# Expert outputs scattered straight to token order: routing columns carried in dispatched rows, per-tile indirect stores, and dense reads in the final sums

A Trainium2 kernel in Tile, reviewed for correctness before it was run.

## The reference

~~~python
import numpy as np
import jax
import jax.numpy as jnp
def _softmax(x, axis=-1):
    return jax.nn.softmax(x, axis=axis)
def _gelu(x):
    return jax.nn.gelu(x, approximate=True)
def _silu(x):
    return jax.nn.silu(x)
def _sigmoid(x):
    return jax.nn.sigmoid(x)
def _layernorm(x, axis=-1, eps=1e-05):
    m = jnp.mean(x, axis=axis, keepdims=True)
    v = jnp.var(x, axis=axis, keepdims=True)
    return (x - m) / jnp.sqrt(v + eps)
def _scatter_add(tgt, idx, src, axis=0):
    return tgt.at[idx].add(src)
def _segment_sum(src, seg, n):
    return jax.ops.segment_sum(src, seg, n)
kernel_name = 'mk_seq_preln_d1_jaxref_r8_1b1e2f'
def setup_inputs(seed: int=0):
    np.random.seed(seed)
    _w = jnp.asarray
    def _L0_attn_setup():
        import jax, jax.numpy as jnp
        import numpy as np
        B, T, D = (2, 256, 128)
        H = 16
        HD = D // H
        key = jax.random.key(seed)
        ks = jax.random.split(key, 6)
        s = D ** (-0.5)
        x = jax.random.normal(ks[0], (B, T, D), dtype=jnp.float32)
        Wq = jax.random.normal(ks[1], (D, D), dtype=jnp.float32) * s
        Wk = jax.random.normal(ks[2], (D, D), dtype=jnp.float32) * s
        Wv = jax.random.normal(ks[3], (D, D), dtype=jnp.float32) * s
        Wo = jax.random.normal(ks[4], (D, D), dtype=jnp.float32) * s
        bo = jnp.zeros((D,), dtype=jnp.float32)
        return {'x': x, 'Wq': Wq, 'Wk': Wk, 'Wv': Wv, 'Wo': Wo, 'bo': bo}
    _L0_attn_in = _L0_attn_setup()
    def _L0_ffn_setup():
        import jax, jax.numpy as jnp
        import numpy as np
        TEMPERATURE = 1.0
        TOPK = 2
        key = jax.random.key(seed)
        ks = jax.random.split(key, 6)
        S, B, H, F, E = (256, 4, 128, 512, 8)
        x = jax.random.normal(ks[0], (S, B, H), dtype=jnp.float32)
        gate_w = jax.random.normal(ks[1], (E, H), dtype=jnp.float32) * (1.0 / np.sqrt(H))
        w1 = jax.random.normal(ks[2], (E, H, F), dtype=jnp.float32) * (1.0 / np.sqrt(H))
        b1 = jnp.zeros((E, F), dtype=jnp.float32)
        w2 = jax.random.normal(ks[3], (E, F, H), dtype=jnp.float32) * (1.0 / np.sqrt(F))
        b2 = jnp.zeros((E, H), dtype=jnp.float32)
        return {'x': x, 'gate_w': gate_w, 'w1': w1, 'b1': b1, 'w2': w2, 'b2': b2}
    _L0_ffn_in = _L0_ffn_setup()
    _d = {'L0_attn_x': _L0_attn_in['x'], 'L0_attn_Wq': _L0_attn_in['Wq'], 'L0_attn_Wk': _L0_attn_in['Wk'], 'L0_attn_Wv': _L0_attn_in['Wv'], 'L0_attn_Wo': _L0_attn_in['Wo'], 'L0_attn_bo': _L0_attn_in['bo'], 'L0_ffn_gate_w': _L0_ffn_in['gate_w'], 'L0_ffn_w1': _L0_ffn_in['w1'], 'L0_ffn_b1': _L0_ffn_in['b1'], 'L0_ffn_w2': _L0_ffn_in['w2'], 'L0_ffn_b2': _L0_ffn_in['b2']}
    _x0 = _d['L0_attn_x']
    _d['L0_attn_x'] = jax.random.normal(jax.random.fold_in(jax.random.key(seed), 1), (8, 512, 128), dtype=_x0.dtype)
    del _x0
    return _d
def reference(L0_attn_x, L0_attn_Wq, L0_attn_Wk, L0_attn_Wv, L0_attn_Wo, L0_attn_bo, L0_ffn_gate_w, L0_ffn_w1, L0_ffn_b1, L0_ffn_w2, L0_ffn_b2):
    def _L0_attn_ref(x, Wq, Wk, Wv, Wo, bo):
        import jax, jax.numpy as jnp
        import numpy as np
        B, T, D = (2, 256, 128)
        H = 16
        HD = D // H
        b, t, _ = x.shape
        scale = HD ** (-0.5)
        q = (x @ Wq).reshape(b, t, H, HD)
        k = (x @ Wk).reshape(b, t, H, HD)
        v = (x @ Wv).reshape(b, t, H, HD)
        s = jnp.einsum('bqhd,bkhd->bhqk', q * scale, k)
        causal = jnp.tril(jnp.ones((t, t), dtype=bool))
        s = jnp.where(causal[None, None], s, -jnp.inf)
        p = jax.nn.softmax(s, axis=-1)
        o = jnp.einsum('bhqk,bkhd->bqhd', p, v).reshape(b, t, H * HD)
        return o @ Wo + bo
    def _L0_ffn_ref(x, gate_w, w1, b1, w2, b2):
        import jax, jax.numpy as jnp
        import numpy as np
        TEMPERATURE = 1.0
        TOPK = 2
        s, b, h = x.shape
        x_flat = x.reshape(s * b, h)
        logits = x_flat @ gate_w.T
        probs = jax.nn.softmax(logits / TEMPERATURE, axis=-1)
        topk_probs, topk_idx = jax.lax.top_k(probs, TOPK)
        hidden = jax.nn.relu(jnp.einsum('th,ehf->tef', x_flat, w1) + b1[None])
        all_out = jnp.einsum('tef,efh->teh', hidden, w2) + b2[None]
        gathered = jnp.take_along_axis(all_out, topk_idx[:, :, None], axis=1)
        y_flat = jnp.sum(gathered * topk_probs[:, :, None], axis=1)
        return y_flat.reshape(s, b, h)
    x = L0_attn_x
    x = x + _L0_attn_ref(_layernorm(x, axis=-1), L0_attn_Wq, L0_attn_Wk, L0_attn_Wv, L0_attn_Wo, L0_attn_bo)
    x = x + _L0_ffn_ref(_layernorm(x, axis=-1), L0_ffn_gate_w, L0_ffn_w1, L0_ffn_b1, L0_ffn_w2, L0_ffn_b2)
    return x
_drawn_inputs = setup_inputs
def setup_inputs(seed=0):
    import zlib
    import numpy as np
    out = dict(_drawn_inputs(seed))
    spreads = {'L0_attn_bo': (0.0, 0.1), 'L0_ffn_b1': (0.0, 0.274), 'L0_ffn_b2': (0.0, 0.1)}
    factors = {}
    for name, (base, spread) in spreads.items():
        noise = np.random.default_rng([zlib.crc32(name.encode()), seed]).standard_normal(out[name].shape)
        drawn = base * np.exp(spread * noise) if base else spread * noise
        out[name] = jnp.asarray(drawn.astype(out[name].dtype))
    for name, factor in factors.items():
        out[name] = (out[name] * factor).astype(out[name].dtype)
    return out
~~~

## The kernel before

This version passed the check below.

Parts that the change does not touch are left out, as marked.

~~~python
from contextlib import ExitStack
import concourse.bass as bass
import concourse.tile as tile
from concourse import mybir
from concourse.bass import ts
from concourse.masks import make_identity, make_causal_mask
from concourse._compat import with_exitstack
F32 = mybir.dt.float32
I32 = mybir.dt.int32
BF16 = mybir.dt.bfloat16
AF = mybir.ActivationFunctionType
ALU = mybir.AluOpType
AX = mybir.AxisListType
PSUM = bass.MemoryType.PSUM
DRAM = bass.MemoryType.DRAM
P = 128
EPS = 1e-5
NEG = -1e30
@with_exitstack
def preln_attn_moe(ctx: ExitStack, tc: tile.TileContext, x, wq, wk, wv, wo, bo,
                   gate_w, w1, b1, w2, b2, out):
    nc = tc.nc
    V = nc.vector
    B, T, D = x.shape
    E, _, F = w1.shape
    H, HD = 16, 8
    NT = T // P
    G, HG = 4, 4
    NP = H // 2
    FC = F // P
    SCALE = HD ** -0.5
    KS = 72
    LEAD = 0.55
    WARM = 40
    XB = 4
    S_UNITS = (
# ... lines 37 to 40 left out
    T_UNITS = (
# ... lines 42 to 44 left out
    )
    GROUPS = ((0, 1, 2, 3), (4, 5, 6), (7,))
    def tiles_of(n):
        return (2 * n * T + E * (P - 1)) // P
    MAXT = max(tiles_of(len(g)) for g in GROUPS)
    WROW = F + FC
    const = ctx.enter_context(tc.tile_pool(name="const", bufs=1))
    work = ctx.enter_context(tc.tile_pool(name="work", bufs=2))
    small = ctx.enter_context(tc.tile_pool(name="small", bufs=2))
    dram = ctx.enter_context(tc.tile_pool(name="dram", bufs=2, space=DRAM))
    slots = ctx.enter_context(tc.tile_pool(name="slots", bufs=1, space=DRAM))
    ps_sc = ctx.enter_context(tc.tile_pool(name="ps_sc", bufs=4, space=PSUM))
    ps_mm = ctx.enter_context(tc.tile_pool(name="ps_mm", bufs=3, space=PSUM))
    ps_o = ctx.enter_context(tc.tile_pool(name="ps_o", bufs=1, space=PSUM))
    def load_x(b):
        t = const.tile([P, NT, D], F32, tag=f"x{b}", name=f"x_{b}")
        nc.sync.dma_start(out=t, in_=x[b].rearrange("(c p) d -> p c d", p=P))
        return t
    xt = {0: load_x(0)}
    def load_w(w, name):
        t = const.tile([P, D], F32, tag=name, name=name)
        nc.sync.dma_start(out=t, in_=w)
        return t
    wq_sb, wk_sb = load_w(wq, "wq_sb"), load_w(wk, "wk_sb")
    wv_sb, wo_sb = load_w(wv, "wv_sb"), load_w(wo, "wo_sb")
    bo_sb = const.tile([P, D], F32, tag="bo", name="bo_sb")
    nc.sync.dma_start(out=bo_sb, in_=bo.partition_broadcast(P))
    xt[1] = load_x(1)
    ident = const.tile([P, P], F32, tag="ident", name="ident")
    make_identity(nc, ident)
    ident_bf = const.tile([P, P], BF16, tag="identbf", name="ident_bf")
    nc.vector.tensor_copy(ident_bf, ident)
    mask = const.tile([P, P], F32, tag="mask", name="mask")
    make_causal_mask(nc, mask, mask_val=NEG)
    mask_bf = const.tile([P, 2, P], BF16, tag="maskbf", name="mask_bf")
    for k in range(2):
        nc.vector.tensor_copy(mask_bf[:, k, :], mask)
    mhalf = const.tile([P, NT], F32, tag="mhalf", name="mhalf")
    nc.gpsimd.memset(mhalf, -0.5)
    ones = const.tile([P, E], F32, tag="ones", name="ones")
    nc.vector.memset(ones, 1.0)
    rev = const.tile([P, NT, E], F32, tag="rev", name="rev")
    VC = HD + 1
    q2_buf, k2_buf, va_buf, pm_buf = [], [], [], []
    ones_bf = const.tile([P, P], BF16, tag="onesbf", name="ones_bf")
    nc.gpsimd.memset(ones_bf, 1.0)
    zeros = const.tile([P, P], F32, tag="zeros", name="zeros")
    nc.gpsimd.memset(zeros, 0.0)
    def packed_buffers(k):
        q2 = const.tile([P, H, T], BF16, tag=f"q2{k}", name=f"q2{k}")
        k2 = const.tile([P, H, T], BF16, tag=f"k2{k}", name=f"k2{k}")
        nc.sync.dma_start(out=k2[KS : KS + 2], in_=ones_bf)
        q2_buf.append(q2)
        k2_buf.append(k2)
        va = const.tile([P, NT, H, VC], F32, tag=f"va{k}", name=f"va{k}")
        nc.gpsimd.memset(va[:, :, :, HD:], 1.0)
        va_buf.append(va)
        pm = const.tile([P, HG, 4, 4], F32, tag=f"pm{k}", name=f"pm{k}")
        nc.gpsimd.memset(pm, NEG)
        pm_buf.append(pm)
    packed_buffers(0)
    def mm_tile(name):
        return ps_mm.tile([P, T], F32, tag="mm", name=name)
    lower_bf = const.tile([P, P], BF16, tag="lowerbf", name="lower_bf")
    number = const.tile([1, MAXT, E], F32, tag="number", name="number")
    gwT = const.tile([P, E], F32, tag="gwT", name="gwT")
    b1T = const.tile([P, E, FC], F32, tag="b1T", name="b1T")
    wrows = slots.tile([E, P, WROW], F32, tag="wrows", name="wrows")
    w2_sb = const.tile([P, FC * E * D], F32, tag="w2", name="w2_sb")
    b2_sb = const.tile([3, E * D], BF16, tag="b2", name="b2_sb")
    xs, ys = [], []
    for k, g in enumerate(GROUPS):
        n = tiles_of(len(g))
        xs.append(slots.tile([n * P, D], F32, tag=f"xs{k}", name=f"xs{k}"))
        ys.append(slots.tile([n * P, D], F32, tag=f"ys{k}", name=f"ys{k}"))
    def setup():
        yield -0.95
        packed_buffers(1)
        yield -0.5
        nc.gpsimd.memset(lower_bf, 1.0)
        nc.gpsimd.affine_select(
            out=lower_bf, in_=lower_bf, pattern=[[1, P]], compare_op=ALU.is_gt,
            fill=0.0, base=0, channel_multiplier=-1,
        )
        nc.gpsimd.iota(
            number, pattern=[[1, MAXT], [0, E]], base=0, channel_multiplier=0,
            allow_small_or_imprecise_dtypes=True,
        )
        for e in range(E):
            nc.gpsimd.memset(rev[:, :, e : e + 1], float(E - e))
        gw_raw = const.tile([E, D], F32, tag="gwraw", name="gw_raw")
        nc.sync.dma_start(out=gw_raw, in_=gate_w)
        b1_raw = const.tile([E * FC, P], F32, tag="b1raw", name="b1_raw")
        nc.sync.dma_start(out=b1_raw, in_=b1.rearrange("e (c f) -> (e c) f", f=P))
        b2_raw = const.tile([E, D], F32, tag="b2raw", name="b2_raw")
        nc.sync.dma_start(out=b2_raw, in_=b2)
        yield 0.4
        for dst, src, n in ((gwT, gw_raw, E), (b1T, b1_raw, E * FC)):
            pt = mm_tile(f"setup_{dst.name}")
            nc.tensor.transpose(pt[:, :n], src, ident[:n, :n])
            nc.vector.tensor_copy(
                dst if n == E else dst.rearrange("p e c -> p (e c)"), pt[:, :n]
            )
        yield 0.5
        nc.sync.dma_start(
            out=wrows[:, :, F:].rearrange("e p c -> p e c"), in_=b1T
        )
        left = b2_raw
        for l in range(3):
            part = const.tile([E, D], BF16, tag=f"b2p{l}", name=f"b2p{l}")
            V.tensor_copy(part, left)
            nc.sync.dma_start(out=b2_sb[l : l + 1], in_=part)
            if l < 2:
                rest = const.tile([E, D], F32, tag=f"b2r{l}", name=f"b2r{l}")
                V.tensor_tensor(rest, left, part, ALU.subtract)
                left = rest
        pieces = []
        for e in range(E):
            pieces.append((wrows[e, :, 0:F], w1[e]))
            pieces.append((
                w2_sb.rearrange("p (c e h) -> p c e h", c=FC, e=E)[:, :, e],
                w2[e].rearrange("(c p) h -> p c h", p=P),
            ))
        for k in range(len(GROUPS)):
            n = xs[k].shape[0] // P
            for c in range(0, n, 4):
                m = min(4, n - c)
                pieces.append((
                    xs[k].rearrange("(c p) d -> p c d", p=P)[:, c : c + m],
                    zeros.unsqueeze(1).to_broadcast([P, m, D]),
                ))
        for n, (dst, src) in enumerate(pieces):
            yield 0.6 + 0.085 * n
            nc.sync.dma_start(out=dst, in_=src)
    def layernorm_T(src, name, t):
        stats = small.tile([P, NT, 6], F32, tag="stats", name=f"stats_{name}")
        mv = small.tile([P, NT, 2], F32, tag="mv", name=f"mv_{name}")
        for c in range(NT):
            nc.vector.bn_stats(stats[:, c, :], src[:, c, :])
            nc.vector.bn_aggr(mv[:, c, :], stats[:, c, :])
        rstd = small.tile([P, NT], F32, tag="rstd", name=f"rstd_{name}")
        ve = small.tile([P, NT], F32, tag="ve", name=f"ve_{name}")
        nc.vector.tensor_scalar(ve, mv[:, :, 1], EPS, None, ALU.add)
        nc.gpsimd.tensor_tensor(rstd, ve, mhalf, ALU.pow)
        yield t[0]
        xn = work.tile(
            [P, NT, D], F32, tag=f"xn{name[0]}", name=f"xn_{name}",
            bufs=1 if name[0] == "a" else XB,
        )
        for c in range(NT):
            nc.vector.tensor_scalar(
                xn[:, c, :], src[:, c, :], mv[:, c, 0:1], rstd[:, c : c + 1],
                ALU.subtract, ALU.mult,
            )
        yield t[1]
        pt = mm_tile(f"xnTp_{name}")
        for c in range(NT):
            nc.tensor.transpose(pt[:, ts(c, P)], xn[:, c, :], ident)
        xnT = work.tile([P, T], F32, tag=f"xnT{name[0]}", name=f"xnT_{name}", bufs=1)
        nc.scalar.copy(xnT, pt)
        return xn, xnT
    packed, shifted, attended, added = set(), set(), set(), set()
    def project():
        by_fours = []
        for n, w in (("wq4", wq_sb), ("wk4", wk_sb)):
            w4 = const.tile([P, D], F32, tag=n, name=n)
# ... lines 211 to 213 left out
            )
            by_fours.append(w4)
        for b in range(B):
            yield b - 1.8
            if 0 < b < B - 1:
                xt[b + 1] = load_x(b + 1)
            yield b - 1.60
            _, xnT = yield from layernorm_T(xt[b], f"a{b}", (b - 1.49, b - 1.42))
            yield b - 1.36
            if b == 0:
                q_parts = slots.tile([G, 5, HD, HG, T], BF16, tag="qparts", name="qparts_0")
                k_parts = slots.tile([G, 3, HD, HG, T], BF16, tag="kparts", name="kparts_0")
            else:
                q_parts = dram.tile([5, HD, H, T], BF16, tag="qparts", name=f"qparts_{b}")
                k_parts = dram.tile([3, HD, H, T], BF16, tag="kparts", name=f"kparts_{b}")
            part, rest, pq = {}, {}, {}
            def dense(s, w):
                pq[s] = mm_tile(f"pq_{b}_{s}")
                if b == 0:
                    w = by_fours[s]
                nc.tensor.matmul(pq[s], lhsT=w, rhs=xnT, start=True, stop=True)
                part[s] = work.tile([P, 3, T], BF16, tag="part", name=f"part_{b}_{s}")
                nc.scalar.copy(part[s][:, 0, :], pq[s])
            def first_rest(s):
                rest[s] = work.tile([P, T], F32, tag="rest", name=f"rest_{b}_{s}")
                nc.vector.tensor_tensor(rest[s], pq[s], part[s][:, 0, :], ALU.subtract)
            def last_parts(s):
                nc.scalar.copy(part[s][:, 1, :], rest[s])
                (nc.vector if b == 0 and s == 1 else nc.gpsimd).tensor_tensor(
                    part[s][:, 2, :], rest[s], part[s][:, 1, :], ALU.subtract
                )
            queue = (nc.sync, nc.scalar if b == 0 else nc.sync)
            def to_dram(s, dst, places):
                for c, place in places:
                    queue[s].dma_start(
                        out=dst[place].rearrange("d h t -> h d t"),
                        in_=part[s][:, c, :],
                    )
            def all_to_dram(s, dst, g):
                for m, at in ((3, 0), (2, 3))[: 2 - s]:
                    queue[s].dma_start(
                        out=dst[g, at : at + m].rearrange("c d h t -> (d h) c t"),
                        in_=part[s][ts(g, HG * HD), 0:m, :],
                    )
            def pack(s, g=None):
                dst, src = ((q2_buf, q_parts), (k2_buf, k_parts))[s]
                n = slice(0, H) if g is None else slice(HG * g, HG * g + HG)
                for r in range(3):
                    o = r if s == 0 else 0
                    queue[s].dma_start(
                        out=dst[b % 2][24 * r : 24 * r + 24, n],
                        in_=(src if g is None else src[g])[o : o + 3].rearrange(
                            "c d h t -> (c d) h t"
                        ),
# ... lines 268 to 279 left out
            if b > 0:
# ... lines 281 to 283 left out
                to_dram(1, k_parts, k_slots)
            else:
                for g in range(G + 1):
                    if g < G:
# ... lines 288 to 292 left out
                yield b - 1.18
            nc.gpsimd.tensor_tensor(
                xt[b], xt[b], bo_sb.unsqueeze(1).to_broadcast([P, NT, D]), ALU.add
            )
# ... lines 297 to 322 left out
    def shifts():
        late = []
        def transposed(b, g, nh):
# ... lines 326 to 329 left out
            nmT = small.tile([32, P], BF16, tag="nmT", name=f"nmT_{b}_{g}")
            nc.scalar.copy(nmT, pt[:32, :P])
            late.append(lambda: rows(b, g, nmT))
        def rows(b, g, nmT):
            for l in range(2):
                (nc.scalar if b == 0 else nc.sync).dma_start(
# ... lines 336 to 339 left out
        for b in range(B):
            for g in range(G):
# ... lines 342 to 346 left out
                for pr in range(2):
                    n = 2 * g + pr
                    for i, unit in enumerate(S_UNITS):
                        yield t0 + (3 * pr + i) / 24
                        for v, bank in enumerate(unit):
                            ps = ps_sc.tile(
# ... lines 353 to 381 left out
                nm = small.tile([P, 2, 2, NT], F32, tag="nm", name=f"nm_{b}_{g}")
# ... lines 383 to 388 left out
                nh = small.tile([P, 2, 2, 2, NT], BF16, tag="nh", name=f"nh_{b}_{g}")
# ... lines 390 to 397 left out
    def in_order(ins):
        for last in (selects[0], indirect[0]):
            if last is not None:
                tc.add_manual_dep(
# ... lines 402 to 408 left out
    def attend():
        products, late, on = [], [], {}
        po = ps_o.tile([P, T], F32, tag="po", name="po")
        V.memset(po, 0.0)
        def go_on():
# ... lines 414 to 417 left out
            for step in ready:
                step()
        def at_cols(pt, unit, u, at, W):
            v = u if len(unit) == 2 else 0
            return pt[:, v, at : at + W]
        def product(b, g, pts, unit, first, last):
            va = va_buf[b % 2]
            for j in sorted({j for bank in unit for _, j, _ in bank}):
                W = T - j * P
# ... lines 427 to 438 left out
            if last:
                ob = work.tile([P, T], F32, tag="ob", name=f"ob_{b}_{g}", bufs=1)
# ... lines 441 to 444 left out
        def divide(b, ob, g):
            if g == 0:
                on[b] = work.tile([P, NT, D], F32, tag="on", name=f"on_{b}", bufs=1)
# ... lines 448 to 451 left out
            rd = small.tile([P, NT * HG], F32, tag="rd", name=f"rd_{b}_{g}")
# ... lines 453 to 463 left out
        def out_T(b):
# ... lines 465 to 467 left out
            oT = work.tile([P, T], F32, tag="oT", name=f"oT_{b}", bufs=1)
# ... lines 469 to 480 left out
        for b in range(B):
            for g in range(G):
# ... lines 483 to 485 left out
                for i, unit in enumerate(T_UNITS):
                    pts = []
                    for pr in range(2):
                        yield b + g / G + (2 * i + pr + 0.5) / 24
                        n = 2 * g + pr
                        pt = work.tile(
                            [P, 2, T], F32, tag="pt", name=f"pt_{b}_{n}_{i}", bufs=6
                        )
                        for v, bank in enumerate(unit):
                            ps = ps_sc.tile(
# ... lines 496 to 525 left out
    gate = const.tile([P, B, 2, NT], F32, tag="gate", name="gate")
    pick = const.tile([P, B, 2, NT * E], F32, tag="pick", name="pick")
    rank = const.tile([P, B, NT * E], F32, tag="rank", name="rank")
    xn2, carry, slot, owner, begin, scatters = {}, {}, {}, {}, {}, {}
    def route():
        for b in range(B):
            group = next(g for g in GROUPS if b in g)
            now = [b + 1.24]
            def soon(step=0.03 if b == B - 1 else 0.035):
                now[0] += step
                return now[0]
# ... lines 537 to 547 left out
            def t8(tag, dtype=F32):
                return small.tile([P, NT, E], dtype, tag=tag, name=f"{tag}_{b}", bufs=1)
            def t1(tag):
                return small.tile([P, NT], F32, tag=tag, name=f"{tag}_{b}", bufs=1)
# ... lines 552 to 561 left out
            sm = t1("sm")
            V.tensor_reduce(sm, ex, AX.X, ALU.add)
            rs = t1("rs")
            V.reciprocal(rs, sm)
            pb = t8("pb")
            V.tensor_tensor(pb, ex, wide(rs), ALU.mult)
            left = pb
            for k in range(2):
                m = gate[:, b, k, :]
                V.tensor_reduce(m, left, AX.X, ALU.max)
                eq = t8(f"eq{k}")
                V.tensor_tensor(eq, left, wide(m), ALU.is_equal)
                V.tensor_tensor(eq, eq, rev, ALU.mult)
                km = t1(f"km{k}")
                V.tensor_reduce(km, eq, AX.X, ALU.max)
                f = pick[:, b, k, :].rearrange("p (c e) -> p c e", e=E)
                V.tensor_tensor(f, eq, wide(km), ALU.is_equal)
                if k == 0:
                    left = t8("left")
                    V.scalar_tensor_tensor(left, f, -2.0, pb, ALU.mult, ALU.add)
                yield soon()
            sel = t8("sel", BF16)
            V.tensor_tensor(
                sel.rearrange("p c e -> p (c e)"), pick[:, b, 0, :], pick[:, b, 1, :],
                ALU.add,
            )
            before = small.tile([P, NT + 1, E], BF16, tag="before", name=f"before_{b}")
            if b == group[0]:
                V.memset(before[:, 0, :], 0.0)
            else:
                V.tensor_copy(before[:, 0, :], carry[b - 1])
            for c in range(NT):
                V.tensor_tensor(
                    before[:, c + 1, :], before[:, c, :], sel[:, c, :], ALU.add
                )
            carry[b] = before[:, NT, :]
            yield soon()
            pr = mm_tile(f"pr_{b}")
            nc.tensor.matmul(
                pr[:, : NT * E], lhsT=lower_bf, rhs=sel.rearrange("p c e -> p (c e)"),
                start=True, stop=False,
            )
            nc.tensor.matmul(
                pr[:, : NT * E], lhsT=ones_bf,
                rhs=before[:, 0:NT, :].rearrange("p c e -> p (c e)"), start=False,
                stop=True,
            )
            V.tensor_copy(rank[:, b, :], pr[:, : NT * E])
            if b == group[-1]:
                yield soon()
                yield from dispatch(GROUPS.index(group), soon)
    def dispatch(k, soon):
        group = GROUPS[k]
        b0, n = group[0], len(group)
        nt = tiles_of(n)
        pc = mm_tile(f"pc_{k}")
        nc.tensor.matmul(
            pc[:, :E], lhsT=ones_bf, rhs=carry[group[-1]], start=True, stop=True
        )
        def row(tag, dtype=F32):
            return small.tile([P, E], dtype, tag=tag, name=f"{tag}_{k}", bufs=1)
        up = row("up", I32)
        V.tensor_scalar(up, pc[:, :E], float(P - 1), None, ALU.add)
        V.tensor_scalar(up, up, 7, None, ALU.arith_shift_right)
        tiles = row("tiles")
        V.tensor_copy(tiles, up)
        ends = row("ends")
        V.tensor_tensor_scan(ends, ones, tiles, 0.0, ALU.mult, ALU.add)
        first = row("first")
        V.tensor_tensor(first, ends, tiles, ALU.subtract)
        V.tensor_scalar(first, first, float(P), None, ALU.mult)
        at = small.tile([P, n * NT, E], F32, tag="at", name=f"at_{k}", bufs=1)
        V.tensor_tensor(
            at, rank[:, b0 : b0 + n, :].rearrange("p b (c e) -> p (b c) e", e=E),
            first.unsqueeze(1).to_broadcast([P, n * NT, E]), ALU.add,
        )
        slot[k] = small.tile([P, 2, n * NT], I32, tag="slot", name=f"slot_{k}", bufs=len(GROUPS))
        yield soon()
        for j in range(2):
            mine = small.tile(
                [P, n * NT, E], F32, tag="mine", name=f"mine_{k}_{j}", bufs=1
            )
            V.tensor_tensor(
                mine.rearrange("p (b c) e -> p b (c e)", b=n),
                at.rearrange("p (b c) e -> p b (c e)", b=n),
                pick[:, b0 : b0 + n, j, :], ALU.mult,
            )
            place = small.tile(
                [P, n * NT], F32, tag="place", name=f"place_{k}_{j}", bufs=1
            )
            V.tensor_reduce(place, mine, AX.X, ALU.add)
            V.tensor_copy(slot[k][:, j, :], place)
        yield soon()
        past = small.tile([1, nt, E], F32, tag="past", name=f"past_{k}", bufs=1)
        V.tensor_tensor(
            past, ends[0:1].unsqueeze(1).to_broadcast([1, nt, E]), number[:, :nt, :],
            ALU.is_le,
        )
        own = small.tile([1, nt], F32, tag="own", name=f"own_{k}", bufs=1)
        V.tensor_reduce(own, past, AX.X, ALU.add)
        owner[k] = small.tile([1, nt], I32, tag="owner", name=f"owner_{k}", bufs=len(GROUPS))
        V.tensor_scalar(owner[k], own, float(E - 1), None, ALU.min)
        begin[k] = small.tile([1, nt], I32, tag="begin", name=f"begin_{k}", bufs=len(GROUPS))
        V.tensor_scalar(begin[k], own, float(E - 1), float(D), ALU.min, ALU.mult)
        t = soon((0.09, 0.044, 0.037)[k])
        lanes.append([t, 100 + k, scatter(k, t)])
    def scatter(k, t):
        b0, n = GROUPS[k][0], len(GROUPS[k])
        sent = []
        for i in range(n * NT):
            if i > 0:
                t += (0.09, 0.044, 0.037)[k]
                yield t
            for j in range(2):
                ins = nc.gpsimd.indirect_dma_start(
                    out=xs[k],
                    out_offset=bass.IndirectOffsetOnAxis(
                        ap=slot[k][:, j, i : i + 1], axis=0
                    ),
                    in_=xn2[b0 + i // NT][:, i % NT, :], in_offset=None,
                )
                in_order(ins)
                for other in sent:
                    tc.declare_no_dep(
                        ins.ins, other, reason="every token and choice has its own slot"
                    )
                sent.append(ins.ins)
        scatters[k] = sent
    tiled = set()
    def when(k, i):
        t0, pace = TILES_AT[k]
        return t0 + pace * i
    def experts():
        tiles = [(k, i) for k, g in enumerate(GROUPS) for i in range(tiles_of(len(g)))]
        wt, yo, at, xg = {}, {}, {}, {}
        spare_q = q2_buf[0].rearrange("p h t -> p (h t)").bitcast(F32)
        spare_k = k2_buf[0].rearrange("p h t -> p (h t)").bitcast(F32)
        WTS, XGS = H * T // 2 // WROW, H * T // 2 // (4 * D)
        fetched = [0, 0]
        def ahead(k):
            return 3 if k == 0 else WTS - 1
        def behind(k):
            return 1 if k == 0 else 2
        def fetch_to(n):
            while fetched[0] < min(n, len(tiles)):
                k, i = tiles[fetched[0]]
                if k not in owner:
                    return
                e = nc.sync.value_load(owner[k][0:1, i : i + 1], min_val=0, max_val=E - 1)
                if k == 0:
                    wt[k, i] = work.tile(
                        [P, WROW], F32, tag="wt", name=f"wt_{k}_{i}", bufs=4
                    )
                else:
                    wt[k, i] = spare_q[:, ts(fetched[1] % WTS, WROW)]
                    fetched[1] += 1
                fetched[0] += 1
                nc.sync.dma_start(
                    out=wt[k, i],
                    in_=wrows[bass.ds(e, 1)].rearrange("o p w -> p (o w)"),
                )
        def quad(k, i):
            first = i - i % 4
            return first, min(4, tiles_of(len(GROUPS[k])) - first)
        def rows(first, m):
            return slice(first * P, (first + m) * P)
        def second(k, i, hT):
            first, m = quad(k, i)
            if i == first:
                yo[k, first] = work.tile([P, 4, D], F32, tag="yo", name=f"yo_{k}_{i}")
            py = mm_tile(f"py_{k}_{i}")[:, :D]
            nc.tensor.matmul(
                py, lhsT=ones_bf[0:3, :], rhs=b2_sb[:, bass.ds(at[k, i], D)],
                start=True, stop=False,
            )
            for c in range(FC):
                nc.tensor.matmul(
                    py, lhsT=hT[:, c, :], rhs=w2_sb[:, bass.ds(at[k, i] + c * E * D, D)],
                    start=False, stop=(c == FC - 1),
                )
            if k == 0:
                nc.vector.tensor_copy(yo[k, first][:, i - first, :], py)
            else:
                nc.scalar.copy(yo[k, first][:, i - first, :], py)
        def store(k, i):
            first, m = quad(k, i)
            if i == first + m - 1:
                nc.sync.dma_start(
                    out=ys[k][rows(first, m)].rearrange("(a p) h -> p a h", p=P),
                    in_=yo[k, first][:, :m, :],
                )
                if i == tiles_of(len(GROUPS[k])) - 1:
                    tiled.add(k)
        def gather(k, i):
            first, m = quad(k, i)
            if k == 0:
                t = work.tile([P, 4, D], F32, tag="xg", name=f"xg_{k}_{i}")
            else:
                q = len([a for a in xg if a[0] > 0]) % XGS
                t = spare_k[:, ts(q, 4 * D)].rearrange("p (a d) -> p a d", a=4)
            xg[k, i] = t
            ins = nc.sync.dma_start(
                out=t[:, :m, :],
                in_=xs[k][rows(first, m)].rearrange("(a p) d -> p a d", p=P),
            )
            for other in scatters[k]:
                tc.add_manual_dep(
                    ins.ins, other.name,
                    mybir.DependencyInfo(
                        mybir.DependencyClass.Sync, mybir.DependencyReason.DATA
                    ),
                    reason="rows of any scatter may stand here",
                )
        def transposed(k, i):
            first, m = quad(k, i)
            _, found = nc.values_load_multi_w_load_instructions(
                begin[k][0:1, first : first + m], engines=[mybir.EngineType.PE],
                min_val=0, max_val=(E - 1) * D,
                skip_runtime_bounds_check_because="a count, and its maximum is clamped",
            )
            for j in range(m):
                at[k, first + j] = found[j]
            pt = mm_tile(f"xgTp_{k}_{i}")
            for j in range(m):
                nc.tensor.transpose(pt[:, ts(j, P)], xg[k, i][:, j, :], ident)
            t = work.tile([P, T], F32, tag="xgT", name=f"xgT_{k}_{i}")
            nc.scalar.copy(t[:, : m * P], pt[:, : m * P])
            return t
        quads = [(k, i) for k, i in tiles if quad(k, i)[0] == i]
        yield when(0, 0)
        fetch_to(3)
        gather(0, 0)
        yield when(0, 0.8)
        nxt = transposed(0, 0)
        late = []
        for n, (k, i) in enumerate(tiles):
            first, m = quad(k, i)
            if i == first:
                xgT = nxt
                q = quads.index((k, i))
                follow = quads[q + 1 : q + 2 + (k > 0)]
            yield when(k, i + 1)
            if k == 0:
                ph = mm_tile(f"ph_{k}_{i}")
                hT = work.tile([P, FC, P], F32, tag="hT", name=f"hT_{k}_{i}")
            else:
                ph = ps_sc.tile([P, T], F32, tag="sc", name=f"ph_{k}_{i}")
                hT = work.tile([P, 2, T], F32, tag="pt", name=f"hT_{k}_{i}", bufs=6)
                hT = hT[:, 0, :].rearrange("p (c t) -> p c t", c=FC)
            for c in range(FC):
                nc.tensor.matmul(
                    ph[:, ts(c, P)], lhsT=wt[k, i][:, ts(c, P)],
                    rhs=xgT[:, ts(i - first, P)], start=True, stop=True,
                )
            for c in range(FC):
                bias = wt[k, i][:, F + c : F + c + 1]
                if k > 0 or n % 2 == 0:
                    nc.scalar.activation(hT[:, c, :], ph[:, ts(c, P)], AF.Relu, bias=bias)
                else:
                    nc.vector.tensor_scalar(
                        hT[:, c, :], ph[:, ts(c, P)], bias, 0.0, ALU.add, ALU.max
                    )
            yield when(k, i + 1.4)
            ready = late[: max(0, len(late) + 1 - behind(k))]
            del late[: len(ready)]
            for part in ready:
                second(*part)
            yield when(k, i + 1.7)
            for part in ready:
                store(*part[:2])
            late.append((k, i, hT))
            fetch_to(n + 1 + ahead(k))
            if follow:
                if i == first:
                    for at_quad in follow:
                        if at_quad not in xg:
                            gather(*at_quad)
                if i == first + min(2, m - 1):
                    nxt = transposed(*follow[0])
        for part in late:
            yield when(k, i + 2)
            second(*part)
            yield when(k, i + 2.2)
            store(*part[:2])
    def sums():
        pending, done = [], []
        YS = 5
        got = [0]
        def add_up(left):
            while done and done[0][0] <= 0:
                _, b, c, n = done.pop(0)
                nc.sync.dma_start(
                    out=out[b].rearrange("(c p) d -> p c d", p=P)[:, c : c + n],
                    in_=xt[b][:, c : c + n],
                )
            for d in done:
                d[0] -= 1
            while len(pending) > left:
                y, b, j, c = pending.pop(0)
                V.scalar_tensor_tensor(
                    xt[b][:, c, :], y, gate[:, b, j, c : c + 1], xt[b][:, c, :],
                    ALU.mult, ALU.add,
                )
                n = NT // 2 if b == B - 1 else NT
                if (c + 1) % n == 0 and j == 1:
                    done.append([0, b, c + 1 - n, n])
        t = 0
        for k, group in enumerate(GROUPS):
            t = max(t, when(k, tiles_of(len(group)) + 4))
            for s, b in enumerate(group):
                yield t
                assert k in tiled
                for c in range(NT):
                    yield t
                    add_up(3)
                    for j in range(2):
                        y = q2_buf[1].rearrange("p h t -> p (h t)").bitcast(F32)[:, ts(got[0] % YS, D)]
                        got[0] += 1
                        ins = nc.gpsimd.indirect_dma_start(
                            out=y, out_offset=None, in_=ys[k],
                            in_offset=bass.IndirectOffsetOnAxis(
                                ap=slot[k][:, j, s * NT + c : s * NT + c + 1], axis=0
                            ),
                        )
                        in_order(ins)
                        pending.append((y, b, j, c))
                    t += 0.045 if k == 0 else 0.032
        for left in (2, 0, 0):
            yield t
            add_up(left)
            t += 0.035
    TILES_AT = ((6.35, 0.05), (8.35, 0.03), (9.29, 0.03))
    ORDERED = {
        mybir.EngineType.PE, mybir.EngineType.Activation, mybir.EngineType.DVE,
        mybir.EngineType.SP,
    }
    lanes = []
    with tc.manual_schedule(engines=ORDERED):
        for gen in (setup(), project(), shifts(), attend(), route(), experts(), sums()):
            lanes.append([next(gen), len(lanes), gen])
        while lanes:
            lane = min(lanes)
            try:
                lane[0] = max(lane[0], next(lane[2]))
            except StopIteration:
                lanes.remove(lane)
_INS = ['L0_attn_x', 'L0_attn_Wq', 'L0_attn_Wk', 'L0_attn_Wv', 'L0_attn_Wo', 'L0_attn_bo',
        'L0_ffn_gate_w', 'L0_ffn_w1', 'L0_ffn_b1', 'L0_ffn_w2', 'L0_ffn_b2']
_OUTS = [((8, 512, 128), 'float32')]
def kernel(**inputs):
    import numpy as _np
    import concourse.bacc as _bacc
    import concourse.tile as _tile
    from concourse import mybir as _mybir
    from concourse.bass_utils import run_bass_kernel_spmd as _run
    nc = _bacc.Bacc("TRN2", target_bir_lowering=False, num_devices=1)
    arrays, args = {}, []
    for name in _INS:
        a = _np.ascontiguousarray(inputs[name])
        arrays[f"in_{name}_dram"] = a
        args.append(nc.dram_tensor(f"in_{name}_dram", a.shape, _mybir.dt.from_np(a.dtype), kind="ExternalInput").ap())
    for i, (shape, dtype) in enumerate(_OUTS):
        dt = _mybir.dt.from_np(_np.dtype(dtype))
        args.append(nc.dram_tensor(f"out_{i}_dram", shape, dt, kind="ExternalOutput").ap())
# ... lines 926 to 930 left out
~~~

## The change

Each dispatched row now carries two extra floats: the slot of the token's first choice and the token's number within its group. After an expert tile, the vector engine compares the first with the row's own slot and computes the output row: the token's number for the first choice, that plus `NTOK` for the second, and a spare row for empty slots. Tiles are then scattered into `ys` in token order, so the closing sums can fetch each batch with two dense DMAs instead of many indirect gathers. The aim is to take the row gathers off the tail of the kernel.

~~~diff
--- before.py
+++ after.py
@@ -47,8 +47,10 @@
     def tiles_of(n):
         return (2 * n * T + E * (P - 1)) // P
     MAXT = max(tiles_of(len(g)) for g in GROUPS)
     WROW = F + FC
+    XROW = D + 2
+    NTOK = max(len(g) for g in GROUPS) * T
     const = ctx.enter_context(tc.tile_pool(name="const", bufs=1))
     work = ctx.enter_context(tc.tile_pool(name="work", bufs=2))
     small = ctx.enter_context(tc.tile_pool(name="small", bufs=2))
     dram = ctx.enter_context(tc.tile_pool(name="dram", bufs=2, space=DRAM))
@@ -87,10 +89,12 @@
     VC = HD + 1
     q2_buf, k2_buf, va_buf, pm_buf = [], [], [], []
     ones_bf = const.tile([P, P], BF16, tag="onesbf", name="ones_bf")
     nc.gpsimd.memset(ones_bf, 1.0)
-    zeros = const.tile([P, P], F32, tag="zeros", name="zeros")
-    nc.gpsimd.memset(zeros, 0.0)
+    empty = const.tile([P, XROW], F32, tag="empty", name="empty")
+    nc.gpsimd.memset(empty[:, :D], 0.0)
+    nc.gpsimd.memset(empty[:, D : D + 1], -1.0)
+    nc.gpsimd.memset(empty[:, D + 1 :], float(NTOK))
     def packed_buffers(k):
         q2 = const.tile([P, H, T], BF16, tag=f"q2{k}", name=f"q2{k}")
         k2 = const.tile([P, H, T], BF16, tag=f"k2{k}", name=f"k2{k}")
         nc.sync.dma_start(out=k2[KS : KS + 2], in_=ones_bf)
@@ -106,18 +110,20 @@
     def mm_tile(name):
         return ps_mm.tile([P, T], F32, tag="mm", name=name)
     lower_bf = const.tile([P, P], BF16, tag="lowerbf", name="lower_bf")
     number = const.tile([1, MAXT, E], F32, tag="number", name="number")
+    slot_no = const.tile([P, MAXT], F32, tag="slotno", name="slot_no")
+    token = const.tile([P, NT], F32, tag="token", name="token")
     gwT = const.tile([P, E], F32, tag="gwT", name="gwT")
     b1T = const.tile([P, E, FC], F32, tag="b1T", name="b1T")
     wrows = slots.tile([E, P, WROW], F32, tag="wrows", name="wrows")
     w2_sb = const.tile([P, FC * E * D], F32, tag="w2", name="w2_sb")
     b2_sb = const.tile([3, E * D], BF16, tag="b2", name="b2_sb")
     xs, ys = [], []
     for k, g in enumerate(GROUPS):
         n = tiles_of(len(g))
-        xs.append(slots.tile([n * P, D], F32, tag=f"xs{k}", name=f"xs{k}"))
-        ys.append(slots.tile([n * P, D], F32, tag=f"ys{k}", name=f"ys{k}"))
+        xs.append(slots.tile([n * P, XROW], F32, tag=f"xs{k}", name=f"xs{k}"))
+        ys.append(slots.tile([2 * NTOK + 1, D], F32, tag=f"ys{k}", name=f"ys{k}"))
     def setup():
         yield -0.95
         packed_buffers(1)
         yield -0.5
@@ -129,8 +135,13 @@
         nc.gpsimd.iota(
             number, pattern=[[1, MAXT], [0, E]], base=0, channel_multiplier=0,
             allow_small_or_imprecise_dtypes=True,
         )
+        for t in (slot_no, token):
+            nc.gpsimd.iota(
+                t, pattern=[[P, t.shape[1]]], base=0, channel_multiplier=1,
+                allow_small_or_imprecise_dtypes=True,
+            )
         for e in range(E):
             nc.gpsimd.memset(rev[:, :, e : e + 1], float(E - e))
         gw_raw = const.tile([E, D], F32, tag="gwraw", name="gw_raw")
         nc.sync.dma_start(out=gw_raw, in_=gate_w)
@@ -170,9 +181,9 @@
             for c in range(0, n, 4):
                 m = min(4, n - c)
                 pieces.append((
                     xs[k].rearrange("(c p) d -> p c d", p=P)[:, c : c + m],
-                    zeros.unsqueeze(1).to_broadcast([P, m, D]),
+                    empty.unsqueeze(1).to_broadcast([P, m, XROW]),
                 ))
         for n, (dst, src) in enumerate(pieces):
             yield 0.6 + 0.085 * n
             nc.sync.dma_start(out=dst, in_=src)
@@ -187,20 +198,20 @@
         nc.vector.tensor_scalar(ve, mv[:, :, 1], EPS, None, ALU.add)
         nc.gpsimd.tensor_tensor(rstd, ve, mhalf, ALU.pow)
         yield t[0]
         xn = work.tile(
-            [P, NT, D], F32, tag=f"xn{name[0]}", name=f"xn_{name}",
+            [P, NT, D if name[0] == "a" else XROW], F32, tag=f"xn{name[0]}", name=f"xn_{name}",
             bufs=1 if name[0] == "a" else XB,
         )
         for c in range(NT):
             nc.vector.tensor_scalar(
-                xn[:, c, :], src[:, c, :], mv[:, c, 0:1], rstd[:, c : c + 1],
+                xn[:, c, :D], src[:, c, :], mv[:, c, 0:1], rstd[:, c : c + 1],
                 ALU.subtract, ALU.mult,
             )
         yield t[1]
         pt = mm_tile(f"xnTp_{name}")
         for c in range(NT):
-            nc.tensor.transpose(pt[:, ts(c, P)], xn[:, c, :], ident)
+            nc.tensor.transpose(pt[:, ts(c, P)], xn[:, c, :D], ident)
         xnT = work.tile([P, T], F32, tag=f"xnT{name[0]}", name=f"xnT_{name}", bufs=1)
         nc.scalar.copy(xnT, pt)
         return xn, xnT
     packed, shifted, attended, added = set(), set(), set(), set()
@@ -650,8 +661,12 @@
                 [P, n * NT], F32, tag="place", name=f"place_{k}_{j}", bufs=1
             )
             V.tensor_reduce(place, mine, AX.X, ALU.add)
             V.tensor_copy(slot[k][:, j, :], place)
+            if j == 0:
+                for s, b in enumerate(group):
+                    V.tensor_copy(xn2[b][:, :, D], place[:, ts(s, NT)])
+                    V.tensor_scalar(xn2[b][:, :, D + 1], token, float(s * T), None, ALU.add)
         yield soon()
         past = small.tile([1, nt, E], F32, tag="past", name=f"past_{k}", bufs=1)
         V.tensor_tensor(
             past, ends[0:1].unsqueeze(1).to_broadcast([1, nt, E]), number[:, :nt, :],
@@ -686,18 +701,18 @@
                         ins.ins, other, reason="every token and choice has its own slot"
                     )
                 sent.append(ins.ins)
         scatters[k] = sent
-    tiled = set()
+    tiled = {}
     def when(k, i):
         t0, pace = TILES_AT[k]
         return t0 + pace * i
     def experts():
         tiles = [(k, i) for k, g in enumerate(GROUPS) for i in range(tiles_of(len(g)))]
-        wt, yo, at, xg = {}, {}, {}, {}
+        wt, yo, at, xg, to = {}, {}, {}, {}, {}
         spare_q = q2_buf[0].rearrange("p h t -> p (h t)").bitcast(F32)
         spare_k = k2_buf[0].rearrange("p h t -> p (h t)").bitcast(F32)
-        WTS, XGS = H * T // 2 // WROW, H * T // 2 // (4 * D)
+        WTS, XGS = H * T // 2 // WROW, H * T // 2 // (4 * XROW)
         fetched = [0, 0]
         def ahead(k):
             return 3 if k == 0 else WTS - 1
         def behind(k):
@@ -742,24 +757,47 @@
             if k == 0:
                 nc.vector.tensor_copy(yo[k, first][:, i - first, :], py)
             else:
                 nc.scalar.copy(yo[k, first][:, i - first, :], py)
+        sent = {k: [] for k in range(len(GROUPS))}
         def store(k, i):
             first, m = quad(k, i)
-            if i == first + m - 1:
-                nc.sync.dma_start(
-                    out=ys[k][rows(first, m)].rearrange("(a p) h -> p a h", p=P),
-                    in_=yo[k, first][:, :m, :],
-                )
-                if i == tiles_of(len(GROUPS[k])) - 1:
-                    tiled.add(k)
+            if i == first:
+                x = xg[k, first]
+                other = small.tile([P, 4], F32, tag="other", name=f"other_{k}_{i}")
+                V.tensor_tensor(
+                    other[:, :m], x[:, :m, D], slot_no[:, first : first + m],
+                    ALU.not_equal,
+                )
+                goal = small.tile([P, 4], F32, tag="goal", name=f"goal_{k}_{i}")
+                V.scalar_tensor_tensor(
+                    goal[:, :m], other[:, :m], float(NTOK), x[:, :m, D + 1],
+                    ALU.mult, ALU.add,
+                )
+                to[k, first] = small.tile([P, 4], I32, tag="to", name=f"to_{k}_{i}", bufs=3)
+                V.tensor_copy(to[k, first][:, :m], goal[:, :m])
+            ins = nc.gpsimd.indirect_dma_start(
+                out=ys[k],
+                out_offset=bass.IndirectOffsetOnAxis(
+                    ap=to[k, first][:, i - first : i - first + 1], axis=0
+                ),
+                in_=yo[k, first][:, i - first, :], in_offset=None,
+            )
+            in_order(ins)
+            for other in sent[k]:
+                tc.declare_no_dep(
+                    ins.ins, other, reason="every slot has its own row, or one nobody reads"
+                )
+            sent[k].append(ins.ins)
+            if i == tiles_of(len(GROUPS[k])) - 1:
+                tiled[k] = sent[k]
         def gather(k, i):
             first, m = quad(k, i)
             if k == 0:
-                t = work.tile([P, 4, D], F32, tag="xg", name=f"xg_{k}_{i}")
+                t = work.tile([P, 4, XROW], F32, tag="xg", name=f"xg_{k}_{i}")
             else:
                 q = len([a for a in xg if a[0] > 0]) % XGS
-                t = spare_k[:, ts(q, 4 * D)].rearrange("p (a d) -> p a d", a=4)
+                t = spare_k[:, ts(q, 4 * XROW)].rearrange("p (a d) -> p a d", a=4)
             xg[k, i] = t
             ins = nc.sync.dma_start(
                 out=t[:, :m, :],
                 in_=xs[k][rows(first, m)].rearrange("(a p) d -> p a d", p=P),
@@ -782,14 +820,14 @@
             for j in range(m):
                 at[k, first + j] = found[j]
             pt = mm_tile(f"xgTp_{k}_{i}")
             for j in range(m):
-                nc.tensor.transpose(pt[:, ts(j, P)], xg[k, i][:, j, :], ident)
+                nc.tensor.transpose(pt[:, ts(j, P)], xg[k, i][:, j, :D], ident)
             t = work.tile([P, T], F32, tag="xgT", name=f"xgT_{k}_{i}")
             nc.scalar.copy(t[:, : m * P], pt[:, : m * P])
             return t
         quads = [(k, i) for k, i in tiles if quad(k, i)[0] == i]
-        yield when(0, 0)
+        yield when(0, -4)
         fetch_to(3)
         gather(0, 0)
         yield when(0, 0.8)
         nxt = transposed(0, 0)
@@ -843,54 +881,53 @@
             second(*part)
             yield when(k, i + 2.2)
             store(*part[:2])
     def sums():
-        pending, done = [], []
-        YS = 5
-        got = [0]
-        def add_up(left):
-            while done and done[0][0] <= 0:
-                _, b, c, n = done.pop(0)
+        t, done = 0, []
+        def store(left):
+            while len(done) > left:
+                b, c, n = done.pop(0)
                 nc.sync.dma_start(
                     out=out[b].rearrange("(c p) d -> p c d", p=P)[:, c : c + n],
                     in_=xt[b][:, c : c + n],
                 )
-            for d in done:
-                d[0] -= 1
-            while len(pending) > left:
-                y, b, j, c = pending.pop(0)
-                V.scalar_tensor_tensor(
-                    xt[b][:, c, :], y, gate[:, b, j, c : c + 1], xt[b][:, c, :],
-                    ALU.mult, ALU.add,
-                )
-                n = NT // 2 if b == B - 1 else NT
-                if (c + 1) % n == 0 and j == 1:
-                    done.append([0, b, c + 1 - n, n])
-        t = 0
         for k, group in enumerate(GROUPS):
-            t = max(t, when(k, tiles_of(len(group)) + 4))
+            last = k == len(GROUPS) - 1
+            t = max(t, when(k, tiles_of(len(group)) + (4 if last else 7)))
             for s, b in enumerate(group):
                 yield t
-                assert k in tiled
+                spare = q2_buf[1].rearrange("p h t -> p (h t)").bitcast(F32)
+                y = spare[:, ts(b % 4, 2 * NT * D)].rearrange(
+                    "p (j c d) -> p j c d", j=2, c=NT
+                )
+                for j in range(2):
+                    ins = (nc.scalar if last and j else nc.sync).dma_start(
+                        out=y[:, j],
+                        in_=ys[k][j * NTOK + s * T : j * NTOK + (s + 1) * T].rearrange(
+                            "(c p) d -> p c d", p=P
+                        ),
+                    )
+                    for other in tiled[k]:
+                        tc.add_manual_dep(
+                            ins.ins, other.name,
+                            mybir.DependencyInfo(
+                                mybir.DependencyClass.Sync, mybir.DependencyReason.DATA
+                            ),
+                            reason="a row may come from any tile",
+                        )
                 for c in range(NT):
+                    t += 0.05
                     yield t
-                    add_up(3)
                     for j in range(2):
-                        y = q2_buf[1].rearrange("p h t -> p (h t)").bitcast(F32)[:, ts(got[0] % YS, D)]
-                        got[0] += 1
-                        ins = nc.gpsimd.indirect_dma_start(
-                            out=y, out_offset=None, in_=ys[k],
-                            in_offset=bass.IndirectOffsetOnAxis(
-                                ap=slot[k][:, j, s * NT + c : s * NT + c + 1], axis=0
-                            ),
+                        V.scalar_tensor_tensor(
+                            xt[b][:, c, :], y[:, j, c, :], gate[:, b, j, c : c + 1],
+                            xt[b][:, c, :], ALU.mult, ALU.add,
                         )
-                        in_order(ins)
-                        pending.append((y, b, j, c))
-                    t += 0.045 if k == 0 else 0.032
-        for left in (2, 0, 0):
-            yield t
-            add_up(left)
-            t += 0.035
+                    store(0)
+                    n = NT // 2 if b == B - 1 else NT
+                    if (c + 1) % n == 0:
+                        done.append((b, c + 1 - n, n))
+        store(0)
     TILES_AT = ((6.35, 0.05), (8.35, 0.03), (9.29, 0.03))
     ORDERED = {
         mybir.EngineType.PE, mybir.EngineType.Activation, mybir.EngineType.DVE,
         mybir.EngineType.SP,
~~~

## The check

The check is the build for the chip, then a run in the instruction-level simulator with its race detector on. The run must end, and the outputs must be finite and agree with the reference within bounds. The ways it can end:

A. it passes
B. a data race: two accesses to the same memory (SBUF, PSUM or DRAM) that nothing orders, a PSUM bank conflict among them
C. a semaphore race: a wait that different increments can meet, or an increment or clear that is not ordered with a wait and can change what the wait sees
D. deadlock or hang: instructions wait on each other for ever, whether the build finds the cycle, the simulator stops, or the run times out
E. NaN or inf turns up in an output or on the way
F. wrong values: finite, but they differ from the reference by more than the check allows
G. a read of memory that was never written or still holds another tile's data, or an access out of bounds
H. the build refuses the kernel: no space, an operand or instruction that the hardware rules do not allow, or a check of the builder such as low-precision accumulation
I. the chip stops the program with an error

## The review, before the run

**Index arithmetic.** T is 512, `NTOK` is 4*512 = 2048 and `XROW` is 130.
- `token[p,c]` = 128c+p matches the "(c p) d" layout. `slot_no[p,i]` = 128i+p matches the "(a p) d" gather. Every value is below 5000, so exact in fp32.
- `place` for j = 0 is copied into column D of `xn2`, and both choices send that same row.
- At the first slot `not_equal` gives 0 and the goal is the token. At the second it gives 1 and the goal is 2048 + token.
- Empty rows hold -1 and 2048, so their goal is 4096. That is the last row of the `[2 * NTOK + 1, D]` tensor and is in bounds.
- The dense reads cover rows `j * NTOK + s * T` onwards. Each is written exactly once, and row 4096 is never read.

**Initialisation.** All three column ranges of `empty` are set and `xs` is filled from it. Columns D and D+1 of `xn2` are written in `dispatch` before `scatter` is queued. The transposes take only `:D`.

**Buffers.**
- `xg` for k = 0 has two slots. The new read `x = xg[k, first]` is traced while tile first+1 runs, before the gather two quads on needs the slot.
- For k > 0 the ring has 4096 // 520 = 7 pieces. The last ends at 3640, and reuse is seven quads apart.
- `y` takes four pieces of 1024 floats, exactly filling `q2_buf[1]`. Batch b+4 reuses batch b's piece, and Tile sees that overlap.
- `to` has three slots and `yo` two. Their releases wait only on earlier traced DMAs, so there is no cycle.

**Trace order.**
- `gather(0, 0)` moves to 6.35 - 0.2 = 6.15 and needs `scatters[0]`. With S the sum of the route's `soon` steps, the last scatter of group 0 is at 4.24 + S + 0.09 + 1.35, so S must be below 0.47.
- The previous version passed with the group 1 gather at 8.235 after 7.24 + S + 0.044 + 0.484, which already forces S below 0.467. The new start is therefore safe.
- `tiled[0]` is set near 8.43 and used at 8.65. `tiled[1]` is set near 9.37 and used at 9.49. `tiled[2]` is set near 9.78 and used near 10.09.

**Ordering of `ys`.** Each dense read has a Sync dependency on every store in `tiled[k]`, as the gather from `xs` already has on its scatters. Accumulation into `xt` keeps j = 0 before j = 1, and the final `store(0)` drains the last output.

**Space.** SBUF grows by well under 1 KiB per partition. A count of the visible tiles comes to about 207 KB of the roughly 213 KB usable. It is tight, and some tiles are not shown.

**Least trusted place.** `tc.declare_no_dep(... "every slot has its own row, or one nobody reads")` removes the order between stores that are not disjoint. Group 0 has 39*128 = 4992 slots for 4096 rows, so 896 rows go to row 4096, from many tiles and several times within one DMA.
- The Trainium skill's DMA page says that one writer of a repeated scatter row survives, and that DMAs on the same engine are not ordered. On the chip this is harmless, because the row is never read.
- `yo` reuse orders a quad only against the quad two later, so neighbouring tiles stay unordered.
- A detector that compares the actual rows of unordered stores would report write against write on row 4096.
- The earlier scatters into `xs` used the same declaration on one whole-tensor destination and passed. Whole-tensor ranges alone are therefore not reported when a pair is declared independent or shares the queue. That favours a pass but does not settle it, since those rows really were distinct.

**Numerics.** The arithmetic on the data is unchanged. Empty rows give finite outputs.

Chances: A 61%, B 23%, C 2%, D 3%, E 1%, F 3%, G 3%, H 3%, I 1%.

Forecast: A

## The result

The version failed with a data race.

~~~text
RaceCondition: Single-core race (core 0)
WRITE(ys0_134) without proper synchronization with prior op WRITE(ys0_134) that updates DMASW0_49 to 96, but this WRITE only waited on DMASW0_49 >= 80. Both are SDMA packets (numbered per (queue, engine) ring, over the whole run, in the order their producers registered them): prior is packets on SWDGE queue 0 (qPoolDynamic) engines 0,1,2,3,4,5,6,7,8,9,10,11,12,13,14,15 (#40 on engine 0); current is packets on SWDGE queue 0 (qPoolDynamic) engines 0,1,2,3,4,5,6,7,8,9,10,11,12,13,14,15 (#44 on engine 0): the two DMAs spray these bytes over their engines differently (or the simulator does not know [cut]
Prior Instruction I-5681 :  PL DMACopy wait:S[DVE_49]>=887 out=[dt.float32@ys0_134_set:[[128, 4097], [1, 128]]] in=[dt.float32@yo_0_8_5665_set:[[512, 128], [1, 128]], dt.int32@to_0_8_5677_set:[[4, 128], [1, 1]], R[Pool_last_index_5679]] queue=qPoolDynamic mode=Copy oob_is_err=True cce_op=AluOpType.bypass single_packet=False ant_dge_precooked=False  update:S[DMASW0_49]+=16
Current Instruction I-5939 :  PL DMACopy wait:S[DVE_49]>=916 out=[dt.float32@ys0_134_set:[[128, 4097], [1, 128]]] in=[dt.float32@yo_0_12_5915_set:[[512, 128], [1, 128]], dt.int32@to_0_12_5935_set:[[4, 128], [1, 1]], R[Pool_last_index_5937]] queue=qPoolDynamic mode=Copy oob_is_err=True cce_op=AluOpType.bypass single_packet=False ant_dge_precooked=False  update:S[DMASW4_49]+=16
~~~

## The repair

A later version passed the same check. Against the failing version:

~~~diff
--- before.py
+++ after.py
@@ -116,19 +116,19 @@
     gwT = const.tile([P, E], F32, tag="gwT", name="gwT")
     b1T = const.tile([P, E, FC], F32, tag="b1T", name="b1T")
     wrows = slots.tile([E, P, WROW], F32, tag="wrows", name="wrows")
     w2_sb = const.tile([P, FC * E * D], F32, tag="w2", name="w2_sb")
     b2_sb = const.tile([3, E * D], BF16, tag="b2", name="b2_sb")
     xs, ys = [], []
     for k, g in enumerate(GROUPS):
         n = tiles_of(len(g))
         xs.append(slots.tile([n * P, XROW], F32, tag=f"xs{k}", name=f"xs{k}"))
-        ys.append(slots.tile([2 * NTOK + 1, D], F32, tag=f"ys{k}", name=f"ys{k}"))
+        ys.append(slots.tile([2 * NTOK + n * P, D], F32, tag=f"ys{k}", name=f"ys{k}"))
     def setup():
         yield -0.95
         packed_buffers(1)
         yield -0.5
         nc.gpsimd.memset(lower_bf, 1.0)
         nc.gpsimd.affine_select(
             out=lower_bf, in_=lower_bf, pattern=[[1, P]], compare_op=ALU.is_gt,
             fill=0.0, base=0, channel_multiplier=-1,
         )
@@ -767,18 +767,24 @@
                 V.tensor_tensor(
                     other[:, :m], x[:, :m, D], slot_no[:, first : first + m],
                     ALU.not_equal,
                 )
                 goal = small.tile([P, 4], F32, tag="goal", name=f"goal_{k}_{i}")
                 V.scalar_tensor_tensor(
                     goal[:, :m], other[:, :m], float(NTOK), x[:, :m, D + 1],
                     ALU.mult, ALU.add,
                 )
+                gap = small.tile([P, 4], F32, tag="gap", name=f"gap_{k}_{i}")
+                V.scalar_tensor_tensor(
+                    gap[:, :m], x[:, :m, D], 0.0, slot_no[:, first : first + m],
+                    ALU.is_lt, ALU.mult,
+                )
+                V.tensor_tensor(goal[:, :m], goal[:, :m], gap[:, :m], ALU.add)
                 to[k, first] = small.tile([P, 4], I32, tag="to", name=f"to_{k}_{i}", bufs=3)
                 V.tensor_copy(to[k, first][:, :m], goal[:, :m])
             ins = nc.gpsimd.indirect_dma_start(
                 out=ys[k],
                 out_offset=bass.IndirectOffsetOnAxis(
                     ap=to[k, first][:, i - first : i - first + 1], axis=0
                 ),
                 in_=yo[k, first][:, i - first, :], in_offset=None,
             )
~~~

## Which parts matter

Each of these was run through the same check:

- only the part of the repair at lines 125 to 125 (from `ys.append(slots.tile([2 * NTOK + 1, D], F32, tag=f"ys{k}", name=f"ys{k`) of the failing version: failed with a data race, as before

## Why

Every empty slot of a group is sent to one shared row, and the stores that write that row are declared independent of each other.

**Where the shared row comes from.** `empty` holds -1 in column D and `float(NTOK)` = 2048 in column D + 1. For such a row, `other` (`ALU.not_equal` against `slot_no`) is 1. The goal is then 1 * 2048 + 2048 = 4096, the last row of `[2 * NTOK + 1, D]`. Group 0 has 39 * 128 = 4992 slots and 4 * 512 * 2 = 4096 token choices. So 896 slots aim at row 4096, and they are spread over at least seven tiles: each expert is padded to whole tiles, and any tiles left over at the end are wholly empty.

**Why the stores are unordered.** All stores of a group write the same tile `ys[k]`, and the tracker would order them. This loop removes that order:

`for other in sent[k]:` / `tc.declare_no_dep(ins.ins, other, reason="every slot has its own row, or one nobody reads")`

The first half of the reason makes a pair disjoint. The second half does not: rows that nobody reads are still written twice. What remains is indirect order and whatever `in_order(ins)` adds, whose lines are partly left out; the message below shows that it added no wait for the earlier store to land. A `yo` slot is reused two quads later (the pool has `bufs=2`), so neighbouring quads stay unordered.

**The message.** The prior instruction reads `yo_0_8` and `to_0_8`, so it is a store of the quad that begins at tile 8. The current one reads `yo_0_12` and `to_0_12`, the next quad. The prior store raises `DMASW0_49` to 96, while the current one had waited only for 80. Nothing makes the later store wait until the earlier one has landed. Both are on SWDGE queue 0. The tool did not accept the common queue as order, saying that the two DMAs spray these bytes over their engines differently, or that it does not know (the text is cut there).

**What the repair does.** `gap` is `slot_no` where `x[:, :m, D]` is below 0, and 0 elsewhere. Adding it sends an empty slot to 4096 + its own slot number. Real rows carry a slot of 0 or more, so their goal does not change. The tensor grows to `2 * NTOK + n * P` rows, 4096 + 4992 = 9088 for group 0, and the largest possible index is 9087.

**Cure or silence.** This is a cure. `declare_no_dep` stays as it was, and its claim that every slot has its own row becomes true, both across stores and within one store.

The part run decides between the two halves. The larger tensor alone failed with a data race as before, because no index then moves off row 4096. The change of the goal is what removes the overlap. The larger tensor is needed to hold the new indices; the index change without it would pass the last row of the old tensor, on instructions that print `oob_is_err=True` (not run).

Dropping the `declare_no_dep` loop should also order the stores, at the cost of serialising them (not run).

**Not settled.** The printed access patterns cover the whole tensor, `[[128, 4097], [1, 128]]`. That the detector compares the rows actually written is inferred from the repaired version passing under the same declaration. Why this pair was reported first probably depends on where the routing puts the padding, which is not shown. Nor is it shown whether the check would object to row 4096 being named several times within one store.

## On a chip

By the code, no output should be harmed: the dense reads stop at row 4095, so the undetermined contents of row 4096 reach nothing. The Trainium skill's DMA page says that a repeated scatter row keeps one writer's data and that DMAs through the same engine are not ordered, so only that unread row would vary; no chip run is shown.

## The review in hindsight

The review named the cause and the place but chose A. It counted the 896 rows bound for row 4096, quoted the `declare_no_dep` line, and saw that `yo` reuse leaves neighbours unordered. The reported pair comes from two neighbouring quads.

The step that went wrong is the weight given to "That favours a pass". The sentence before it, that whole-tensor ranges alone are not reported for such pairs, agrees with the repaired version, which passed with the same declaration. The review even added "but does not settle it, since those rows really were distinct", and still gave A 61%. The scatters into `xs` passed with rows that never coincide. A detector that compares real rows and one that trusts the declaration would both have passed them, so that precedent says nothing about coinciding rows.

The code already showed the difference. The earlier reason reads "every token and choice has its own slot", which is true of every pair. The new one adds "or one nobody reads", which concedes an overlap. The check's class B asks only for two accesses to the same memory that nothing orders, whether or not anything reads the bytes later.

The review's index arithmetic, trace order and buffer counts met no objection in the runs: the repaired version keeps them, apart from the goal of empty slots and the size of `ys`, and passed.

## What to carry to other kernels

When a change declares writes independent, prove that the rows are disjoint for every pair, padding and empty slots included; a dump row shared by several unordered DMAs is a write-write race even if nothing reads it. Give each padding slot its own spare row, enlarge the tensor to match, and check the largest index. An earlier pass of the same declaration on distinct rows is no evidence for rows that coincide, and a shared DMA queue does not supply the missing order.
